# A change to a kernel

A Trainium2 kernel in raw Bass. Each change is traced through the code before it is run; then its result is given, and at the end why.

## The inputs

From the reference program:

~~~python
kernel_name = 'mk_perceiver_d1_seqx_r2_46bd22'
~~~

The reference program's inputs, by name, type and shape:

~~~text
x: float32 [16, 64, 2048]
ctx_4096: float32 [16, 1601, 2048]
L0_xattn_conv_w: float32 [1, 2, 7]
L0_xattn_bn_gamma: float32 [1]
L0_xattn_bn_beta: float32 [1]
L0_attn_wq: float32 [2048, 2048]
L0_attn_wk: float32 [2048, 512]
L0_attn_wv: float32 [2048, 512]
L0_attn_wo: float32 [2048, 2048]
L0_ffn_gate_w: float32 [8, 2048]
L0_ffn_base_w: float32 [2048, 2048]
L0_ffn_base_b: float32 [2048]
L0_ffn_lora_A: float32 [8, 16, 2048]
L0_ffn_lora_B: float32 [8, 2048, 16]
~~~

## The kernel

This version passes the check below. Parts that the changes do not touch are left out, as marked.

~~~python
import numpy as np
import concourse.bass as bass
import concourse.mybir as mybir
F32 = mybir.dt.float32
F32R = mybir.dt.float32r
BF16 = mybir.dt.bfloat16
ALU = mybir.AluOpType
ACT = mybir.ActivationFunctionType
AX = mybir.AxisListType
B, C, L, CM = 16, 64, 2048, 1601
K = 38
NT = 16
HT = 512
HB = 8
EPS = 1e-5
FMAX = 3.4028234663852886e38
TINY = 1e-20
U32 = mybir.dt.uint32
NEG = -1.0e30
C_ONES, C_SHL, C_SHR, C_ID, C_MASK, C_COS, C_SIN, C_TRI, C_SEL, C_IOTA, C_END = 0, 128, 256, 384, 512, 576, 640, 704, 768, 896, 960
# ... lines 21 to 45 left out
class Queues:
    def __init__(self, nc):
        self.nc = nc
        self.q = {n: [] for n in ("vector", "scalar", "gpsimd", "tensor", "sync")}
        self.sem = {n: nc.alloc_semaphore("s_" + n) for n in ("vector", "scalar", "gpsimd", "tensor")}
        self.count = {n: 0 for n in self.sem}
        self.dcount = {}
    def op(self, eng, fn, waits):
        self.count[eng] += 1
        self.q[eng].append((waits, fn, self.sem[eng], 1))
        return (self.sem[eng], self.count[eng])
    def V(self, fn, *w):
        return self.op("vector", fn, w)
    def A(self, fn, *w):
        return self.op("scalar", fn, w)
    def P(self, fn, *w):
        return self.op("gpsimd", fn, w)
    def T(self, fn, *w):
        return self.op("tensor", fn, w)
    def D(self, eng, sem, out, in_, *w):
        self.dcount[sem] = self.dcount.get(sem, 0) + 16
        self.q[eng].append((w, lambda e: e.dma_start(out, in_), sem, 16))
        return (sem, self.dcount[sem])
    def last(self, eng):
        return (self.sem[eng], self.count[eng])
    def emit(self, eng, e):
        seen = {}
        for waits, fn, sem, inc in self.q[eng]:
# ... lines 74 to 79 left out
            fn(e).then_inc(sem, inc)
def build(nc, ctxT, xT, cw, bn, cst_d, rn, wqkv, wo, wl, wb, gw, bb, out):
    Q = Queues(nc)
    V, A, P, T = Q.V, Q.A, Q.P, Q.T
    x1d = nc.dram_tensor("x1d", [128, 2, NT, HT], F32).ap()
    x2d = nc.dram_tensor("x2d", [128, 2, NT, HT], F32).ap()
    base = (nc.sbuf_base + 63) // 64 * 64
    names = [0]
    def at(off, shape, dt=F32):
        names[0] += 1
        return nc.alloc_sbuf_tensor_at(f"t{names[0]}", [128] + shape, dt, offset=base + off)
    KB = 1024
    top = [128 * KB]
    def sb(shape, dt=F32):
        n = 1
        for s in shape:
            n *= s
        n *= 2 if dt == BF16 else 4
        off = top[0]
        top[0] += (n + 31) // 32 * 32
        return at(off, shape, dt)
    def sem(n):
        return nc.alloc_semaphore(n)
    XN = at(0, [2, NT, HT])
    ATH = at(0, [NT, HT], F32R)
    ATL = at(32 * KB, [NT, HT], F32R)
    AF0 = at(0, [NT, HT])
    AF1 = at(32 * KB, [NT, HT])
    XF0 = at(64 * KB, [NT, HT])
    XF1 = at(96 * KB, [NT, HT])
    XL_ = at(64 * KB, [NT, HT], F32R)
    XH_ = at(96 * KB, [NT, HT], F32R)
    AL_ = ATL
    NR = 8
    RS = (CM * 4 + 63) // 64 * 64
    ring = [at(64 * KB + i * RS, [CM]) for i in range(NR)]
# ... lines 116 to 120 left out
    scr = at(o, [CM], BF16); o += 3232
    L4 = at(o, [2, NT, 4])
    dq = [at(o + 256 * y, [NT, 7], BF16) for y in range(2)]
    o += 512
    L2 = at(o, [2, NT, 2]); o += 256
    nT = at(o, [2, 2]); o += 32
    assert o <= 128 * KB, o
    G = ring[0]
# ... lines 129 to 132 left out
    eqb = at(64 * KB + RS + 2 * KB + 256, [64])
    prb = at(64 * KB + RS + 2 * KB + 512, [64])
    tk = at(64 * KB + RS + 2 * KB + 768, [40])
    sm = at(64 * KB + RS + 3 * KB, [16])
    idx = at(64 * KB + RS + 3 * KB + 64, [1], U32)
    fl2 = at(64 * KB + RS + 3 * KB + 128, [4])
# ... lines 139 to 148 stand in the diff
    SB = [sb([HT]) for _ in range(2)]
    PTs = [sb([HT]) for _ in range(2)]
    qr_off = top[0]
    qr = [sb([HT]) for _ in range(2)]
    qs_off = top[0]
    qs = sb([HT])
    t1 = sb([HT])
    raw = [sb([4, 128]) for _ in range(4)]
    wh = [sb([4, 128], F32R) for _ in range(4)]
    wlo = [sb([4, 128], F32R) for _ in range(4)]
    rc = [sb([HT]) for _ in range(2)]
    ev = [sb([HT]) for _ in range(2)]
    assert top[0] - mask_off >= 64 * KB
    cand = at(mask_off, [B, NT, C])
    lsq = [at(mask_off + 60 * KB + 2 * KB * i, [HT]) for i in range(2)]
    gwr = at(mask_off + 56 * KB, [NT, 8])
    cst = sb([C_END])
    Mn = sb([HT])
    Rs = sb([HT])
    r1_off = top[0]
    R1 = sb([HT])
    thr = at(r1_off, [B, NT])
    cut = at(r1_off + KB, [B, NT])
    stat_off = top[0]
    stat = sb([4, B, NT])
    flg = at(stat_off, [B, NT])
    rid = at(stat_off + KB, [B, NT])
    v8 = at(stat_off + 2 * KB, [2, NT, 8])
    cnt = at(stat_off + 3 * KB, [3, 2, NT])
    ins = at(stat_off + 3 * KB + 384, [3, 2, NT], U32)
    identb = at(stat_off + 3 * KB + 768, [128], BF16)
# ... lines 180 to 194 stand in the diff
    PA, PS_, PT, PO = ps[0:3], ps[3], ps[4:6], ps[6:8]
    d_c = sem("d_c"); d_x = [sem("d_x0"), sem("d_x1")]
    d_r = [sem(f"d_r{i}") for i in range(NR)]
    d_w = [sem(f"d_w{i}") for i in range(4)]
    d_xr = [sem("d_xr0"), sem("d_xr1")]
    d_s = sem("d_s"); d_s2 = sem("d_s2"); d_rc = [sem("d_rc0"), sem("d_rc1")]
    d_o = [sem("d_o0"), sem("d_o1")]
    d_ln = sem("d_ln")
    ones = cst[:, C_ONES:C_ONES + 128]
    ident = cst[:, C_ID:C_ID + 128]
    k_c = Q.D("sync", d_c, cst[:, :], cst_d)
    k_c = Q.D("sync", d_c, w16[:, 0:14], cw)
    k_c = Q.D("sync", d_c, w16[:, 14:16], bn)
    k_c = Q.D("sync", d_c, bbs[:, :], bb)
    k_c = Q.D("sync", d_c, gwr[:, :, :], gw)
    k_c = Q.D("sync", d_c, rid[:, :, :], rn.rearrange("p (b t) -> p b t", t=NT))
# ... lines 211 to 215 left out
    def layernorm(x, scratch, bank, waits, bank_free):
        k = V(lambda e: e.tensor_reduce(R1[:, :], over_t(x[:, :, :]), AX.X, ALU.add), *waits)
        k = T(lambda e: e.matmul(bank[:, :], ones, R1[:, :], start=True, stop=True), k, bank_free, k_c)
        k = V(lambda e: e.tensor_scalar(Mn[:, :], bank[:, :], 1.0 / L, None, ALU.mult), k)
        a = V(lambda e: e.tensor_tensor(x[:, 0:11, :], x[:, 0:11, :], bc(Mn[:, :], 11), ALU.subtract), k)
        b = P(lambda e: e.tensor_tensor(x[:, 11:16, :], x[:, 11:16, :], bc(Mn[:, :], 5), ALU.subtract), k)
        k1 = A(lambda e: e.activation(scratch[:, 0:11, :], x[:, 0:11, :], ACT.Square), a)
        k2 = A(lambda e: e.activation(scratch[:, 11:16, :], x[:, 11:16, :], ACT.Square), b)
        k = V(lambda e: e.tensor_reduce(R1[:, :], over_t(scratch[:, :, :]), AX.X, ALU.add), k1, k2)
        k = T(lambda e: e.matmul(bank[:, :], ones, R1[:, :], start=True, stop=True), k)
        k = V(lambda e: e.tensor_scalar(Mn[:, :], bank[:, :], 1.0 / L, EPS, ALU.mult, ALU.add), k)
        bf = k
# ... lines 228 to 235 stand in the diff
        b0 = None
        for h in range(2):
            x = XN[:, h, :, :]
            def total_of(e, x=x):
                for t in range(NT):
                    m = e.matmul(ps[6][:, :], ones, x[:, t, :], start=(t == 0), stop=(t == NT - 1))
                return m
            k = T(total_of, k_x[h], k_c, b0)
            km = A(lambda e: e.activation(Mn[:, :], ps[6][:, :], ACT.Copy, scale=1.0 / L), k,
                   Q.last("gpsimd") if h else None)
            for t in range(NT):
                xt = x[:, t, :]
                k1 = P(lambda e, xt=xt: e.tensor_tensor(xt, xt, Mn[:, :], ALU.subtract), km)
                k2 = P(lambda e, xt=xt, t=t: e.tensor_tensor(lsq[t % 2][:, :], xt, xt, ALU.mult), k1, sq[t % 2])
# ... lines 250 to 262 left out
    NG = B * NT // 2
# ... lines 264 to 267 left out
    freed = [[] for _ in range(NR)]
    kl, kA, kB, kC, kD, kv8 = {}, {}, {}, {}, {}, {}
    kcp = {}
    SHRINK = float(np.float32(1.0) - np.float32(2.0 ** -24))
    k_scr = [None]
    k_thr = V(lambda e: e.memset(thr[:, :, :], FMAX))
    k_cut = V(lambda e: e.memset(cut[:, :, :], float(C)))
    small_free = [[], []]
    def where(n):
        return n // NT % 2, n % NT
    def load(n):
        s = n % NR
        b, t = n // NT, n % NT
# ... lines 281 to 304 stand in the diff
        q = bankn[0] % 6
        bankn[0] += 1
        y, t = where(n)
        k = V(lambda e, m=m, n=n: e.tensor_scalar(Mb[m][:, :], ring[n % NR][:, :], sc_ap, None, ALU.is_gt), kw, mbf[m])
        kc = k
        def fn(e, m=m, q=q):
            for c in range(13):
                w = min(128, CM - 128 * c)
                mm = e.matmul(ps[q][:, 0:w], identb[:, :], Mb[m][:, 128 * c:128 * c + w], start=(c == 0), stop=(c == 12))
            return mm
        k = T(fn, k, bankf[q], k_idb)
        mbf[m] = k
        return q, k, kc, (y, t, step)
    def gather_counts(lst):
        for q, k, _, (y, t, step) in lst:
            k_scr[0] = bankf[q] = A(lambda e, q=q, y=y, t=t, step=step: e.activation(
                scr[:, 0:128], ps[q][:, 0:128], ACT.Copy, accum_out=cnt[:, step, y, t:t + 1]), k, k_scr[0])
        return k_scr[0]
    def narrow(y, t, step, bound, kin, dst, src, half):
        k = V(lambda e: e.tensor_scalar(ins[:, step, y, t:t + 2], cnt[:, step, y, t:t + 2], bound, None, ALU.is_lt), kin)
        V(lambda e: e.tensor_copy(dst, src[:, :, 0:half]))
        k = Q.last("vector")
# ... lines 327 to 342 stand in the diff
        v4, f = v8[:, y, :, 3], flg[:, b, :]
        k = V(lambda e: e.tensor_scalar(i3, cnt[:, 2, y, :], float(K), None, ALU.is_lt), kC[(b + 1) * NT // 2 - 1])
        k = V(lambda e: e.copy_predicated(thr[:, b, :], i1, v4), k)
        k = V(lambda e: e.copy_predicated(thr[:, b, :], i2, L4[:, y, :, 1]), k)
        k = V(lambda e: e.copy_predicated(thr[:, b, :], i3, L2[:, y, :, 0]), k)
        r0, r1 = cnt[:, 0, y, :], cnt[:, 1, y, :]
        e7 = dq[y]
        k = V(lambda e: e.tensor_tensor(f, i1, i2, ALU.mult), k)
        k = V(lambda e: e.tensor_tensor(f, f, i3, ALU.mult), k)
        k = V(lambda e: e.scalar_tensor_tensor(r0, v4, TINY, i1, ALU.is_lt, ALU.mult), k)
        k = V(lambda e: e.tensor_tensor(f, f, r0, ALU.max), k)
        k = V(lambda e: e.tensor_scalar(i1, v4.bitcast(U32), 0x7FFFFF, None, ALU.bitwise_and), k)
        k = V(lambda e: e.tensor_scalar(r0, i1, float(0x7FFFFF), None, ALU.is_equal), k)
        k = V(lambda e: e.tensor_tensor(f, f, r0, ALU.max), k)
        k = V(lambda e: e.tensor_tensor(e7[:, :, :], v8[:, y, :, 0:7], v8[:, y, :, 1:8], ALU.is_equal), k)
        k = V(lambda e: e.tensor_reduce(r1, e7[:, :, :], AX.X, ALU.max), k)
        k = V(lambda e: e.tensor_tensor(f, f, r1, ALU.max), k)
        small_free[y] = [k]
        return k
    bg = ln0()
    k_ln0 = [None]
    next_load = 0
# ... lines 365 to 392 stand in the diff
    rows = ctxT.rearrange("b l c -> (b l) c")
    def chain(e):
        n = [0]
        def do(ins_):
            n[0] += 1
            ins_.then_inc(w_s, 1)
# ... lines 399 to 401 left out
    def pick(e, do):
        do(e.tensor_reduce(fl2[:, 0:1], flf, AX.X, ALU.max))
# ... lines 404 to 409 left out
    def open_rows_v(e):
# ... lines 411 to 419 left out
        with e.While(head):
# ... lines 421 to 430 left out
            do(e.tensor_scalar(sm[:, 1:2], sm[:, 0:1], -1.0, float(K), ALU.mult, ALU.add))
            do(e.tensor_scalar(eqb[:, :], c64[:, :], T38, None, ALU.is_equal))
            do(e.tensor_tensor_scan(prb[:, :], cst[:, C_ONES:C_ONES + C], eqb[:, :], 0.0, ALU.mult, ALU.add))
            do(e.tensor_scalar(eqb[:, :], prb[:, :], sm[:, 1:2], None, ALU.is_le, ALU.add, accum_out=sm[:, 2:3]))
            do(e.tensor_scalar(sm[:, 3:4], sm[:, 2:3], float(C), None, ALU.is_lt))
            do(e.tensor_tensor(fl2[:, 1:2], fl2[:, 1:2], sm[:, 3:4], ALU.max))
            do(e.tensor_scalar(oh[:, :], rif, sm[:, 8:9], None, ALU.is_equal))
            do(e.copy_predicated(thf, oh[:, :], T38.to_broadcast([128, 256])))
            do(e.copy_predicated(ctf, oh[:, :], sm[:, 2:3].to_broadcast([128, 256])))
            do(e.copy_predicated(flf, oh[:, :], sm[:, 11:12].to_broadcast([128, 256])))
            pick(e, do)
# ... lines 442 to 448 stand in the diff
                do(e.tensor_tensor(kf2[:, :, :], cb, tb, ALU.is_equal))
                do(e.tensor_tensor(ke[:, :, :], io, ub, ALU.is_ge))
                do(e.tensor_tensor(ke[:, :, :], ke[:, :, :], kf2[:, :, :], ALU.mult))
                do(e.copy_predicated(cb, ke[:, :, :], sm[:, 10:11].rearrange("p (a n) -> p a n", n=1)
                                     .to_broadcast([128, NT, C])))
            e.sem_clear(w_s)
# ... lines 455 to 468 left out
                .then_inc(d_g, 16)
            e.wait_ge(d_g, 16)
            e.dma_reset(range(d_g.num, d_g.num + 1))
            e.sem_clear(d_g)
            e.sem_inc(gd_s, 1)
        return e.memset(pend_[:, :], 0.0)
# ... lines 475 to 502 stand in the diff
    st = stat[:, :, :, :].rearrange("p f b t -> p (f b) t")
    kk = V(lambda e: e.tensor_copy(Yp[:, :, 3:19], st), k)
    kl = T(lambda e: e.matmul(PA[1][:, 0:192].rearrange("p (g t) -> p g t", t=3), cst[:, C_SHL:C_SHL + 128],
                              st[:, :, 13:16], start=True, stop=True), k)
    kr = T(lambda e: e.matmul(PA[2][:, 0:192].rearrange("p (g t) -> p g t", t=3), cst[:, C_SHR:C_SHR + 128],
                              st[:, :, 0:3], start=True, stop=True), k)
    kl = V(lambda e: e.tensor_copy(Yp[:, :, 0:3], PA[1][:, 0:192].rearrange("p (g t) -> p g t", t=3)), kl)
    k = V(lambda e: e.tensor_copy(Yp[:, :, 19:22], PA[2][:, 0:192].rearrange("p (g t) -> p g t", t=3)), kr)
    Zf = Z[:, :, :].rearrange("p s (b t) -> p (s b) t", t=NT)
    for ch in range(2):
        for tap in range(7):
            src = Yp[:, ch * 32:ch * 32 + 32, tap:tap + 16]
# ... lines 515 to 519 left out
    def total(src, col):
        k1 = V(lambda e: e.tensor_reduce(sc[:, col + 2:col + 4], src, AX.X, ALU.add), k)
        k2 = T(lambda e: e.matmul(PA[1][:, 0:2], ones, sc[:, col + 2:col + 4], start=True, stop=True), k1)
# ... lines 523 to 527 left out
    k = total(Zt[:, :, :], 4)
    k = V(lambda e: e.tensor_scalar(sc[:, 8:10], sc[:, 4:6], EPS, None, ALU.add), k)
    k = A(lambda e: e.activation(sc[:, 10:12], sc[:, 8:10], ACT.Sqrt), k)
    k = V(lambda e: e.reciprocal(sc[:, 12:14], sc[:, 10:12]), k)
    for s in range(2):
        k = V(lambda e, s=s: e.tensor_scalar(Z[:, s, :], Z[:, s, :], sc[:, 12 + s:13 + s], w16[:, 14:15],
                                             ALU.mult, ALU.mult), k)
    k = V(lambda e: e.tensor_scalar(Z[:, :, :], Z[:, :, :], w16[:, 15:16], 0.0, ALU.add, ALU.max), k)
    k = A(lambda e: e.activation(Zt[:, :, :], Z[:, :, :], ACT.Exp, scale=-1.0), k)
    k = V(lambda e: e.tensor_scalar(Zt[:, :, :], Zt[:, :, :], 1.0, None, ALU.add), k)
    k = V(lambda e: e.reciprocal(A12[:, :, :], Zt[:, :, :]), k)
# ... lines 539 to 568 stand in the diff
        r, s = n % 4, n % NH_
        k = Q.D("sync", d_w[r], raw[r][:, 0:nk, :], src, wst["raw"][r])
        rr, hh, ll = raw[r][:, 0:nk, :], wh[s][:, 0:nk, :], wlo[s][:, 0:nk, :]
        k = A(lambda e: e.activation(hh, rr, ACT.Copy), k, wst["wf"][s])
        k = P(lambda e: e.tensor_tensor(ll, rr, hh.bitcast(F32), ALU.subtract), k, wst["wf"][s])
        wst["raw"][r] = k
        return s, k
    pend = []
    def order(items):
        for it in items:
            pend.append(it)
    AHEAD = 2
    ready = []
# ... lines 582 to 588 stand in the diff
        while steps:
            if next(steps[0], 1) == 1:
                steps.pop(0)
            else:
                return
    def project(X, xk, extra=None, hooks={}, x3=None):
# ... lines 595 to 597 left out
        XHx, XLx = X
        total_ = 4 + (1 if extra else 0)
        for c in range(total_):
# ... lines 601 to 603 left out
            def fn(e, c=c, s=s, nk=nk):
                for q in range(nk):
                    kt = 4 * c + q
                    xh, xl = (XHx[:, kt, :], XLx[:, kt, :]) if c < 4 else (extra[0][:, :], extra[1][:, :])
                    e.matmul(bank[:, :], wh[s][:, q, :], xl, start=(c == 0 and q == 0), stop=False)
                    e.matmul(bank[:, :], wlo[s][:, q, :], xh, start=False, stop=False)
                    m = e.matmul(bank[:, :], wh[s][:, q, :], xh, start=False, stop=(c == total_ - 1 and q == nk - 1))
                return m
# ... lines 612 to 619 left out
    def wblock(w, nb, extra=False):
        src = w[nb]
# ... lines 622 to 626 left out
        for _ in range(n):
            yield
        yield from gen
    def ln_load(dst, src, waits):
        ln_wait[:] = [Q.D("sync", d_ln, dst, src, *waits)]
        for _ in range(8):
            yield
    ln_wait = []
    def ln_steps(x, sq, hi, lo_, wait, out_):
        bank, free = PT[0], st_["PT"][0]
        def reduce_t(src, w):
            for c in range(2):
                cs = slice(256 * c, 256 * c + 256)
                k = V(lambda e, cs=cs: e.tensor_reduce(R1[:, cs], over_t(src[:, :, cs]), AX.X, ALU.add), *(w or ln_wait))
                yield
            w[:] = [k]
        w = [wait] if wait else []
        yield from reduce_t(x, w)
        k = T(lambda e: e.matmul(bank[:, :], ones, R1[:, :], start=True, stop=True), w[0], free)
        yield
        k = V(lambda e: e.tensor_scalar(Mn[:, :], bank[:, :], 1.0 / L, None, ALU.mult), k)
        ks = []
        for c in range(4):
            k1 = V(lambda e, c=c: e.tensor_tensor(x[:, 4 * c:4 * c + 4, :], x[:, 4 * c:4 * c + 4, :],
                                                  bc(Mn[:, :], 4), ALU.subtract), k)
            yield
            ks.append(A(lambda e, c=c: e.activation(sq[:, 4 * c:4 * c + 4, :], x[:, 4 * c:4 * c + 4, :],
                                                    ACT.Square), k1))
        w = [ks[-1]]
        yield
        yield from reduce_t(sq, w)
        k = T(lambda e: e.matmul(bank[:, :], ones, R1[:, :], start=True, stop=True), w[0])
        yield
        k = V(lambda e: e.tensor_scalar(Mn[:, :], bank[:, :], 1.0 / L, EPS, ALU.mult, ALU.add), k)
        st_["PT"][0] = k
        k = A(lambda e: e.activation(R1[:, :], Mn[:, :], ACT.Sqrt), k)
        yield
        k = V(lambda e: e.reciprocal(Rs[:, :], R1[:, :]), k)
        for c in range(5):
            if c < 4:
                k1 = V(lambda e, c=c: e.tensor_tensor(x[:, 4 * c:4 * c + 4, :], x[:, 4 * c:4 * c + 4, :],
                                                      bc(Rs[:, :], 4), ALU.mult), k)
                k2 = A(lambda e, c=c: e.activation(hi[:, 4 * c:4 * c + 4, :], x[:, 4 * c:4 * c + 4, :], ACT.Copy), k1)
            if c > 0:
                out_[:] = [V(lambda e, c=c - 1: e.tensor_tensor(lo_[:, 4 * c:4 * c + 4, :], x[:, 4 * c:4 * c + 4, :],
                                                                hi[:, 4 * c:4 * c + 4, :].bitcast(F32),
                                                                ALU.subtract), kp)]
            kp = k2
            yield
    maskc = cst[:, C_MASK:C_MASK + 64].rearrange("p (a n) -> p a n", a=1).to_broadcast([128, 8, 64])
    swap = [i ^ 1 for i in range(32)]
    def rope(dst, bank, k, dst_free):
        cosb = cst[:, C_COS:C_COS + 64].rearrange("p (a n) -> p a n", a=1).to_broadcast([128, 8, 64])
        sinb = cst[:, C_SIN:C_SIN + 64].rearrange("p (a n) -> p a n", a=1).to_broadcast([128, 8, 64])
        def v3(ap):
            return ap.rearrange("p (a n) -> p a n", n=64)
        a = V(lambda e: e.stream_shuffle(qs[:, :], bank[:, :], swap), k, rope_free[0])
        b_ = V(lambda e: e.tensor_tensor(v3(t1[:, :]), v3(bank[:, :]), cosb, ALU.mult), k, rope_free[0])
        c = P(lambda e: e.tensor_tensor(v3(qs[:, :]), v3(qs[:, :]), sinb, ALU.mult), a)
        d = P(lambda e: e.tensor_tensor(dst, t1[:, :], qs[:, :], ALU.add), b_, c, dst_free)
# ... lines 687 to 693 stand in the diff
            for bb_ in range(HB):
                for hf in range(2):
                    r = slice(64 * hf, 64 * hf + 64)
                    c = slice(64 * bb_, 64 * bb_ + 64)
                    m = e.matmul(PS_[r, c], qr[s][r, c], kT[r, j, c], start=True, stop=True)
            return m
        k = T(fn, kq, kk_, st_["S"])
        st_["qr"][s] = k
        p3 = SB[s][:, :].rearrange("p (a n) -> p a n", n=64)
        s3 = PS_[:, :].rearrange("p (a n) -> p a n", n=64)
        b0 = 16 + s * 32
        k = V(lambda e: e.scalar_tensor_tensor(p3, s3, 0.125, maskc, ALU.mult, ALU.add), k, st_["SB"][s])
# ... lines 706 to 714 left out
    def transpose_p(i, tok):
        s = i % 2
        def fn(e):
            for pr in range(4):
                m = e.transpose(PT[s][:, pr * 128:pr * 128 + 128], SB[s][:, pr * 128:pr * 128 + 128], ident)
            return m
# ... lines 721 to 725 left out
    def times_v(i, tok, kv, at_free):
        j, s = i // 4, i % 2
        def fn(e):
            for bb_ in range(HB):
                pr, r = bb_ // 2, slice(64 * (bb_ % 2), 64 * (bb_ % 2) + 64)
                for hf in range(2):
                    m = e.matmul(PO[bb_ % 2][64 * hf:64 * hf + 64, 64 * pr:64 * pr + 64],
                                 Vt[r, pr, (2 * j + hf) * 64:(2 * j + hf) * 64 + 64],
                                 PTs[s][r, pr * 128 + 64 * hf:pr * 128 + 64 * hf + 64], start=True, stop=True)
            return m
        k = T(fn, tok, kv, st_["O"])
        st_["PTs"][s] = k
        for z in range(2):
            hi = ATH[:, i, :].rearrange("p (a z n) -> p z a n", z=2, n=64)[:, z]
            lo_ = ATL[:, i, :].rearrange("p (a z n) -> p z a n", z=2, n=64)[:, z]
            src = PO[z][:, 0:256].rearrange("p (a n) -> p a n", n=64)
            a = A(lambda e, hi=hi, src=src: e.activation(hi, src, ACT.Copy), k, at_free)
            b_ = V(lambda e, hi=hi, lo_=lo_, src=src: e.tensor_tensor(lo_, src, hi.bitcast(F32), ALU.subtract), a)
        st_["O"] = b_
        return b_
    def qkv_attention(X, xk, region_free, at_free):
# ... lines 747 to 752 left out
        def vturn(j, kx):
            def fn(e):
                for tb in range(4):
                    m = e.transpose(PT[j % 2][:, tb * 128:tb * 128 + 128], SB[j % 2][:, tb * 128:tb * 128 + 128], ident)
                return m
# ... lines 758 to 764 left out
        for j in range(4):
            i, bank, k = project(X, xk, hooks={1: [lambda: vturn(*vt)]} if vt else {})
            kx = V(lambda e, j=j, bank=bank: e.tensor_copy(SB[j % 2][:, :], bank[:, :]), k, st_["SB"][j % 2], region_free)
# ... lines 768 to 770 left out
        last = [None]
# ... lines 772 to 777 left out
        for i in range(16):
            hooks = {0: [], 1: [], 2: []}
            if i == 0:
                hooks[0].append(lambda: vturn(*vt))
            if i >= 2:
                hooks[0].append(lambda i=i: turn(i - 2))
            if i >= 1:
                hooks[1].append(lambda i=i: score(i - 1))
            if i >= 2:
                hooks[2].append(lambda i=i: mul(i - 2))
            pi, bank, k = project(X, xk, hooks=hooks)
            kq[i], bf_ = rope(qr[i % 2][:, :], bank, k, st_["qr"][i % 2] or region_free)
            pa_free[pi] = bf_
# ... lines 791 to 798 stand in the diff
            stores.pop(0)()
    def wo_half(h, X, tail, last):
# ... lines 801 to 807 stand in the diff
            pa_free[i] = k
            rc_free[s] = k
            def store(s=s, nb=nb, k=k):
                ev_free[s] = Q.D("sync", d_o[s], x2d[:, h, nb, :], ev[s][:, :], k)
            stores.append(store)
        flush()
        return list(ev_free), k
    trib = cst[:, C_TRI:C_TRI + 64].rearrange("p (c j) -> p c j", j=8)
    def gate_steps(X, xk, need, out_):
        XHx, XLx = X
        g = Zg
# ... lines 819 to 838 stand in the diff
        for tb in range(4):
            lj = g[:, tb * 8:tb * 8 + 8].rearrange("p (a j) -> p a j", a=1).to_broadcast([128, 8, 8])
            lc = g[:, tb * 8:tb * 8 + 8].rearrange("p (c a) -> p c a", a=1).to_broadcast([128, 8, 8])
            k = V(lambda e, tb=tb, lj=lj, lc=lc: e.tensor_tensor(G4[:, tb, :, :], lj, lc, ALU.is_gt), k)
            k = V(lambda e, tb=tb, lj=lj, lc=lc: e.tensor_tensor(H4[:, tb, :, :], lj, lc, ALU.is_equal), k)
            k = V(lambda e, tb=tb: e.tensor_tensor(H4[:, tb, :, :], H4[:, tb, :, :], trib, ALU.mult), k)
        k = V(lambda e: e.tensor_tensor(g[:, 32:288], g[:, 32:288], g[:, 288:544], ALU.add), k)
        k = V(lambda e: e.tensor_reduce(g[:, 288:320], G4.rearrange("p a c j -> p (a c) j"), AX.X, ALU.add), k)
        k = V(lambda e: e.tensor_scalar(g[:, 288:320], g[:, 288:320], 2.0, None, ALU.is_lt), k)
        l3 = lg.rearrange("p (a c) -> p a c", c=8)
        k = V(lambda e: e.tensor_reduce(g[:, 320:324], l3, AX.X, ALU.max), k)
# ... lines 850 to 874 left out
    def ffn_half(h, X, xk, x2k, kg, low):
        i, bank, kp = project(X, [xk])
        kp = V(lambda e, bank=bank: e.tensor_tensor(t2[:, :], bank[:, :], t2[:, :], ALU.mult), kp, kg)
        pa_free[i] = kp
        a = A(lambda e: e.activation(low[0][:, :], t2[:, :], ACT.Copy), kp)
        kl_ = V(lambda e: e.tensor_tensor(low[1][:, :], t2[:, :], low[0][:, :].bitcast(F32), ALU.subtract), a)
        for nb in range(16):
            s = rcn[0] % 2
            rcn[0] += 1
            kr_ = Q.D("sync", d_rc[s], rc[s][:, :], x2d[:, h, nb, :], rc_free[s], *x2k)
# ... lines 885 to 896 left out
    for h in range(2):
        for nb in qkv_order:
            order(wblock(wqkv, nb))
        for nb in range(16):
            order(wblock(wo, nb))
    for h in range(2):
        order([(wl[:, 4 * c:4 * c + 4, :], 4) for c in range(4)])
        for nb in range(16):
            order(wblock(wb, nb, True))
    def finish():
        while steps:
            step()
# ... lines 909 to 918 stand in the diff
    ks2, kwo = wo_half(0, AX2, tail, last)
    finish()
    kxd2, tail, last = qkv_attention(XX, r1, None, kwo)
    steps.append(later(4, ln_load(XF0[:, :, :], x2d[:, 0, :, :], [*ks2, kxd2])))
    steps.append(ln_steps(XF0, XF1, XH_, XL_, None, r2))
    steps.append(later(8, gate_steps(XX, r2, last, g1)))
    ks3, kwo2 = wo_half(1, AX2, tail, last)
    finish()
    steps.append(later(10, ln_load(AF1[:, :, :], x2d[:, 1, :, :], [*ks3, kwo2])))
    steps.append(ln_steps(AF1, AF0, ATH, ATL, None, r3))
# ... lines 929 to 933 left out
    with nc.Block() as block:
        @block.sync
        def _(e):
            Q.emit("sync", e)
        @block.scalar
        def _(e):
            Q.emit("scalar", e)
        @block.gpsimd
        def _(e):
            Q.emit("gpsimd", e)
        @block.vector
        def _(e):
            Q.emit("vector", e)
        @block.tensor
        def _(e):
# ... lines 949 to 983 left out
    got = r.results[0]["out"]
    return np.ascontiguousarray(got.transpose(1, 3, 0, 2)).reshape(B, C, L)
~~~

## The check

Each version is built for the chip and then run in the instruction-level simulator with its race detector on. The run must end, and the outputs must be finite and agree with the reference within bounds. A version can fail by a data race, a semaphore race, a deadlock, NaN or inf, wrong values, a read of memory that it has not written, or a refusal by the build. The simulator fills memory that was never written with NaN and refuses most reads of bytes that still belong to an earlier tile.

## Change 1, to the kernel above

~~~diff
--- before.py
+++ after.py
@@ -139,10 +139,10 @@
     flu = at(64 * KB + RS + 3 * KB + 192, [2], U32)
     ke = at(64 * KB + 2 * RS, [NT, C], U32)
     kf2 = at(64 * KB + 3 * RS, [NT, C])
-    crc = [at(64 * KB + i * 4 * KB, [NT, C]) for i in range(2)]
-    sbc = [at(72 * KB + i * 4 * KB, [NT, C]) for i in range(2)]
-    jnk = at(80 * KB, [C])
-    Yp = at(88 * KB, [4 * B, 22])
+    crc = [at(96 * KB + i * 4 * KB, [NT, C]) for i in range(2)]
+    sbc = [at(104 * KB + i * 4 * KB, [NT, C]) for i in range(2)]
+    jnk = at(112 * KB, [C])
+    Yp = at(113 * KB, [4 * B, 22])
     mask_off = top[0]
     kT = sb([4, HT])
     Vt = sb([4, HT])
@@ -180,15 +180,15 @@
     lgh = at(stat_off, [HT], F32R)
     lgl = at(stat_off + 2 * KB, [HT], F32R)
     t2 = at(qs_off, [HT])
-    gwh = sb([NT, 8], F32R)
-    gwl = sb([NT, 8], F32R)
+    ggf = sb([16 * NT + 112], F32R)
+    gg = ggf[:, 0:16 * NT].rearrange("p (t a n) -> p t a n", a=2, n=8)
     bbs = sb([NT])
     w16 = sb([16])
-    sc = sb([160])
+    sc = sb([80])
     assert top[0] <= nc.sbuf_usable_end - base, top[0]
-    Z = at(88 * KB + 4 * B * 22 * 4, [2, 256])
-    Zt = at(88 * KB + 4 * B * 22 * 4 + 2048, [2, 256])
-    A12 = at(88 * KB + 4 * B * 22 * 4 + 4096, [2, 256])
+    Z = at(113 * KB + 4 * B * 22 * 4, [2, 256])
+    Zt = at(113 * KB + 4 * B * 22 * 4 + 2048, [2, 256])
+    A12 = at(113 * KB + 4 * B * 22 * 4 + 4096, [2, 256])
     Dm = stat[:, 0, :, :]
     A2 = stat[:, 1, :, :]
     ps = [nc.alloc_psum_tensor(f"ps{i}", [128, 512], F32) for i in range(8)]
@@ -228,8 +228,9 @@
         k = A(lambda e: e.activation(R1[:, :], Mn[:, :], ACT.Sqrt), k)
         k = V(lambda e: e.reciprocal(Rs[:, :], R1[:, :]), k)
         return k, bf
-    kgh = A(lambda e: e.activation(gwh[:, :, :], gwr[:, :, :], ACT.Copy), k_c)
-    k_gw = V(lambda e: e.tensor_tensor(gwl[:, :, :], gwr[:, :, :], gwh[:, :, :].bitcast(F32), ALU.subtract), kgh)
+    kgh = A(lambda e: e.activation(gg[:, :, 0, :], gwr[:, :, :], ACT.Copy), k_c)
+    kgh = A(lambda e: e.activation(ggf[:, 16 * NT:], cst[:, 0:112], ACT.Copy), k_c)
+    k_gw = V(lambda e: e.tensor_tensor(gg[:, :, 1, :], gwr[:, :, :], gg[:, :, 0, :].bitcast(F32), ALU.subtract), kgh)
     k_idb = V(lambda e: e.tensor_copy(identb[:, :], ident), k_c)
     def ln0():
         sq = [None, None]
@@ -281,24 +282,21 @@
         kl[n] = Q.D("sync", d_r[s], ring[s][:, :], ctxT[b].rearrange("(p t) c -> p t c", t=NT)[:, t, :], *freed[s])
     def cand_copy(n):
         b, t = n // NT, n % NT
-        kcp[n] = P(lambda e, n=n, b=b, t=t: e.tensor_copy(cand[:, b, t, :], ring[n % NR][:, 0:C]), kl[n],
-                   k_gw if b >= 14 else None, k_ln0[0] if b == 15 else None)
+        kcp[n] = P(lambda e, n=n, b=b, t=t: e.tensor_copy(cand[:, (b + 8) % 16, t, :], ring[n % NR][:, 0:C]), kl[n],
+                   k_gw if b == 6 else None, k_ln0[0] if b == 7 else None)
     def stage_a(g):
         for n in (2 * g, 2 * g + 1):
             y, t = where(n)
-            if t == 0:
-                for w in small_free[y]:
-                    pass
             k = V(lambda e, n=n, y=y, t=t: e.max(v8[:, y, t, :], ring[n % NR][:, 0:C]), kl[n], *small_free[y])
         y, t = where(2 * g)
-        k = V(lambda e, y=y, t=t, g=g: e.tensor_scalar(nT[:, g % 2, :], v8[:, y, t:t + 2, 3], TINY, -1.0,
-                                                       ALU.max, ALU.mult), k, kA.get(g - 2))
-        for n in (2 * g, 2 * g + 1):
-            y, t = where(n)
-            k_scr[0] = A(lambda e, n=n, y=y, t=t, g=g: e.activation(
-                scr[:, :], ring[n % NR][:, :], ACT.Sign, bias=nT[:, g % 2, n % 2:n % 2 + 1], scale=SHRINK,
-                accum_out=cnt[:, 0, y, t:t + 1]), k, k_scr[0])
-        kA[g] = k_scr[0]
+        return V(lambda e, y=y, t=t, g=g: e.tensor_scalar(nT[:, g % 2, :], v8[:, y, t:t + 2, 3], TINY, -1.0,
+                                                          ALU.max, ALU.mult), k, kA.get(g - 2))
+    def signs(g, u, k):
+        n = 2 * g + u
+        y, t = where(n)
+        kA[g] = k_scr[0] = A(lambda e, n=n, y=y, t=t, g=g: e.activation(
+            scr[:, :], ring[n % NR][:, :], ACT.Sign, bias=nT[:, g % 2, n % 2:n % 2 + 1], scale=SHRINK,
+            accum_out=cnt[:, 0, y, t:t + 1]), k, k_scr[0])
     def count(n, step, sc_ap, kw):
         m = mbn[0] % 3
         mbn[0] += 1
@@ -327,16 +325,23 @@
         w = ins[:, step, y, t:t + 2].rearrange("p (a n) -> p a n", n=1).to_broadcast([128, 2, half])
         return V(lambda e: e.copy_predicated(dst, w, src[:, :, half:2 * half]), k)
     cB, cC = {}, {}
-    def stage_b(g):
+    def narrow_b(g):
         y, t = where(2 * g)
-        k = narrow(y, t, 0, 2.0 * K - CM - 1.0, kA[g], L4[:, y, t:t + 2, :], v8[:, y, t:t + 2, :], 4)
-        cB[g] = [count(n, 1, L4[:, y, n % NT, 1:2], k) for n in (2 * g, 2 * g + 1)]
-    def stage_c(g):
+        return narrow(y, t, 0, 2.0 * K - CM - 1.0, kA[g], L4[:, y, t:t + 2, :], v8[:, y, t:t + 2, :], 4)
+    def count_b(g, u, k):
+        n = 2 * g + u
+        y, t = where(n)
+        cB[g, u] = count(n, 1, L4[:, y, t, 1:2], k)
+    def narrow_c(g):
         y, t = where(2 * g)
-        k = narrow(y, t, 1, float(K), kB[g], L2[:, y, t:t + 2, :], L4[:, y, t:t + 2, :], 2)
-        cC[g] = [count(n, 2, L2[:, y, n % NT, 0:1], k) for n in (2 * g, 2 * g + 1)]
-        for i, n in enumerate((2 * g, 2 * g + 1)):
-            freed[n % NR] = [cC[g][i][2], kcp[n]]
+        return narrow(y, t, 1, float(K), kB[g], L2[:, y, t:t + 2, :], L4[:, y, t:t + 2, :], 2)
+    def count_c(g, u, k):
+        n = 2 * g + u
+        y, t = where(n)
+        cC[g, u] = count(n, 2, L2[:, y, t, 0:1], k)
+        freed[n % NR] = [cC[g, u][2], kcp[n]]
+        if n + NR < B * NT:
+            load(n + NR)
     def stage_d(b):
         y = b % 2
         i1, i2, i3 = (ins[:, s_, y, :] for s_ in range(3))
@@ -365,28 +370,51 @@
     for n in range(NR):
         load(n)
     next_load = NR
+    sx = [0]
+    def sum_xn():
+        for hc in range(2 * C):
+            h, c = hc // C, hc % C
+            src = XN[:, h, :, :].rearrange("p t (b c) -> p c b t", c=C)[:, c]
+            dst = ps[6][:, 128 * h:128 * h + 128].rearrange("p (b t) -> p b t", t=NT)
+            k_sx[0] = T(lambda e, dst=dst, src=src, c=c: e.matmul(dst, cst[:, C_ID:C_ID + 128], src, start=(c == 0),
+                                                                  stop=(c == C - 1)), k_ln0[0])
+            if c % 4 == 3:
+                yield
+    k_sx = [None]
+    sxg = None
     for i in range(NG + 3):
         if i < NG:
-            stage_a(i)
+            ka_ = stage_a(i)
             cand_copy(2 * i)
             cand_copy(2 * i + 1)
+            signs(i, 0, ka_)
+        if bg is None and i % 2 and sxg is not None:
+            next(sxg, 1)
         for _ in range(2):
             if bg is not None and next(bg, 1) == 1:
                 bg = None
                 k_ln0[0] = Q.last("gpsimd")
+                sxg = sum_xn()
         if 1 <= i <= NG:
-            stage_b(i - 1)
+            kn = narrow_b(i - 1)
+            count_b(i - 1, 0, kn)
+            gather_counts([cB[i - 1, 0]])
+        if i < NG:
+            signs(i, 1, ka_)
         if 2 <= i <= NG + 1:
-            stage_c(i - 2)
-            for n in (2 * (i - 2), 2 * (i - 2) + 1):
-                if n + NR < B * NT:
-                    load(n + NR)
+            kc_ = narrow_c(i - 2)
+            count_c(i - 2, 0, kc_)
+            count_c(i - 2, 1, kc_)
         if 1 <= i <= NG:
-            kB[i - 1] = gather_counts(cB[i - 1])
+            count_b(i - 1, 1, kn)
         if 2 <= i <= NG + 1:
-            kC[i - 2] = gather_counts(cC[i - 2])
+            kC[i - 2] = gather_counts([cC[i - 2, 0], cC[i - 2, 1]])
+        if 1 <= i <= NG:
+            kB[i - 1] = gather_counts([cB[i - 1, 1]])
         if i >= 3 and (i - 3) % 8 == 7:
             k_d = stage_d((i - 3) // 8)
+    for _ in sxg:
+        pass
     k_srch = k_d
     k_scp = Q.last("gpsimd")
     f_s, h_s, g_s, gd_s, w_s = sem("f_s"), sem("h_s"), sem("g_s"), sem("gd_s"), sem("w_s")
@@ -442,7 +470,7 @@
         with e.If(e.value_load(flu[0:1, 1:2])):
             do = chain(e)
             for b in range(B):
-                cb = cand[:, b, :, :]
+                cb = cand[:, (b + 8) % 16, :, :]
                 tb = thr[:, b, :].rearrange("p (t a) -> p t a", a=1).to_broadcast([128, NT, C])
                 ub = cut[:, b, :].rearrange("p (t a) -> p t a", a=1).to_broadcast([128, NT, C])
                 io = cst[:, C_IOTA:C_IOTA + C].rearrange("p (a c) -> p a c", a=1).to_broadcast([128, NT, C])
@@ -475,28 +503,31 @@
     d_g = sem("d_g")
     k_open = V(open_rows_v, k_srch, k_scr[0], k_scp, Q.last("tensor"))
     k_pool = P(open_rows_p)
+    k_xrA = Q.D("sync", d_xr[0], XF0[:, :, :], xT[:, 0, :, :], k_open, k_pool)
     cb_free = [None, None]
     k_st = []
     for b in range(B):
         y = b % 2
         xb = XN[:, b // HB, :, (b % HB) * C:(b % HB) * C + C]
-        cb = cand[:, b, :, :]
+        cb = cand[:, (b + 8) % 16, :, :]
         tb = thr[:, b, :].rearrange("p (t a) -> p t a", a=1).to_broadcast([128, NT, C])
         k = V(lambda e, cb=cb, tb=tb: e.tensor_tensor(cb, cb, tb, ALU.is_ge), k_open, k_pool)
-        k1 = P(lambda e, xb=xb, cb=cb, y=y: e.tensor_tensor(crc[y][:, :, :], cb, xb, ALU.mult), k, *(cb_free[y] or []))
-        k2 = P(lambda e, xb=xb, y=y: e.tensor_tensor(sbc[y][:, :, :], xb, crc[y][:, :, :], ALU.subtract), k1)
+        k1 = (V if b % 4 == 3 else P)(lambda e, xb=xb, cb=cb, y=y: e.tensor_tensor(crc[y][:, :, :], cb, xb, ALU.mult),
+                                      k, *(cb_free[y] or []))
+        k2 = P(lambda e, xb=xb, y=y: e.tensor_tensor(sbc[y][:, :, :], xb, crc[y][:, :, :], ALU.subtract), k1,
+               *(cb_free[y] or []))
         for t in range(NT):
             ka = A(lambda e, b=b, y=y, t=t: e.activation(jnk[:, :], crc[y][:, t, :], ACT.Copy,
                                                          accum_out=stat[:, 2, b, t:t + 1]), k1, k_scr[0])
             k_scr[0] = ka
         k_st.append((b, y, k1, k2, ka))
-        if b >= 1 or b == B - 1:
-            for (b_, y_, k1_, k2_, ka_) in ([k_st[b - 1]] if b < B - 1 else k_st[b - 1:]):
-                V(lambda e, b=b_, y=y_: e.tensor_reduce(stat[:, 0, b, :], crc[y][:, :, :], AX.X, ALU.max), k1_)
-                V(lambda e, b=b_, y=y_: e.tensor_reduce(stat[:, 1, b, :], sbc[y][:, :, :], AX.X, ALU.max), k2_)
-                k_cs = V(lambda e, b=b_, y=y_: e.tensor_reduce(stat[:, 3, b, :], sbc[y][:, :, :], AX.X, ALU.add), k2_)
-                cb_free[y_] = [k_cs, ka_]
+        for (b_, y_, k1_, k2_, ka_) in (k_st[b - 1:b] if b >= 1 else []) + (k_st[b:] if b == B - 1 else []):
+            V(lambda e, b=b_, y=y_: e.tensor_reduce(stat[:, 0, b, :], crc[y][:, :, :], AX.X, ALU.max), k1_)
+            k_cs = V(lambda e, b=b_, y=y_: e.tensor_reduce(stat[:, 1, b, :], sbc[y][:, :, :], AX.X, ALU.max), k2_)
+            cb_free[y_] = [k_cs, ka_]
     k_cs2 = k_scr[0]
+    k_cs = V(lambda e: e.tensor_tensor(stat[:, 3, :, :], ps[6][:, 0:256].rearrange("p (b t) -> p b t", t=NT),
+                                       stat[:, 2, :, :], ALU.subtract), k_sx[0], k_cs2)
     Y4 = Yp[:, :, :].rearrange("p (f b) t -> p f b t", f=4)
     k = V(lambda e: e.tensor_scalar(stat[:, 2, :, :], stat[:, 2, :, :], 1.0 / C, C / K, ALU.mult, ALU.mult), k_cs, k_cs2)
     k = V(lambda e: e.tensor_scalar(stat[:, 3, :, :], stat[:, 3, :, :], 1.0 / C, C / (C - K), ALU.mult, ALU.mult), k)
@@ -539,30 +570,80 @@
     k = V(lambda e: e.tensor_tensor(Dm, A12[:, 0, :].rearrange("p (b t) -> p b t", t=NT),
                                     A12[:, 1, :].rearrange("p (b t) -> p b t", t=NT), ALU.subtract), k)
     k_g = V(lambda e: e.tensor_copy(A2, A12[:, 1, :].rearrange("p (b t) -> p b t", t=NT)), k)
-    k_xr = [Q.D("sync", d_xr[h], (XF0, XF1)[h][:, :, :], xT[:, h, :, :], k_g) for h in range(2)]
-    k_x1 = []
-    adds = []
-    for b in range(B):
+    def gated(b, eng=P):
         h = b // HB
-        xr = (XF0, XF1)[h][:, :, (b % HB) * C:(b % HB) * C + C]
         xb = XN[:, h, :, (b % HB) * C:(b % HB) * C + C]
-        dm = Dm[:, b, :].rearrange("p (t a) -> p t a", a=1).to_broadcast([128, NT, C])
-        a2 = A2[:, b, :].rearrange("p (t a) -> p t a", a=1).to_broadcast([128, NT, C])
-        u = cand[:, b, :, :]
-        k = V(lambda e, u=u, dm=dm: e.tensor_tensor(u, u, dm, ALU.mult), k_g)
-        k = V(lambda e, u=u, a2=a2: e.tensor_tensor(u, u, a2, ALU.add), k)
-        k = P(lambda e, u=u, xb=xb: e.tensor_tensor(u, u, xb, ALU.mult), k)
-        adds.append((u, xr, k, h))
-        if b > 0 or b == B - 1:
-            for lu, lx, lk, lh in adds[:len(adds) if b % HB == HB - 1 else -1]:
-                kx = V(lambda e, lu=lu, lx=lx: e.tensor_tensor(lx, lx, lu, ALU.add), lk, k_xr[lh])
-            adds = adds[len(adds):] if b % HB == HB - 1 else adds[-1:]
-        if b % HB == HB - 1:
-            k_x1.append(kx)
-    k_sx1 = [Q.D("sync", d_s, x1d[:, h, :, :], (XF0, XF1)[h][:, :, :], k_x1[h]) for h in range(2)]
-    k_sx1 = k_sx1[1]
+        u = cand[:, (b + 8) % 16, :, :]
+        nt = NT // 2
+        dm = Dm[:, b, nt:].rearrange("p (t a) -> p t a", a=1).to_broadcast([128, NT - nt, C])
+        a2 = A2[:, b, nt:].rearrange("p (t a) -> p t a", a=1).to_broadcast([128, NT - nt, C])
+        for t in range(nt):
+            ka = A(lambda e, t=t: e.activation(u[:, t, :], u[:, t, :], ACT.Identity, scale=Dm[:, b, t:t + 1],
+                                               bias=A2[:, b, t:t + 1]), k_g)
+        k = V(lambda e: e.tensor_tensor(u[:, nt:, :], u[:, nt:, :], dm, ALU.mult), k_g)
+        k = V(lambda e: e.tensor_tensor(u[:, nt:, :], u[:, nt:, :], a2, ALU.add), k)
+        return u, P(lambda e: e.tensor_tensor(u, u, xb, ALU.mult), k, ka)
+    def pair(x, q):
+        return x[:, :, 128 * q:128 * q + 128]
+    def bcp(ap, q):
+        return ap[:, 128 * q:128 * q + 128].rearrange("p (a n) -> p a n", a=1).to_broadcast([128, NT, 128])
+    def sums(src, q, k):
+        def fn(e):
+            for t in range(NT):
+                m = e.matmul(ps[q][:, 0:128], ones, src[:, t, 128 * q:128 * q + 128], start=(t == 0), stop=(t == NT - 1))
+            return m
+        return T(fn, *k)
+    gt_, kx1, kst, kc1, kr1, kl1_ = {}, {}, {}, {}, {}, {}
+    d_sp = [sem(f"d_sp{q}") for q in range(4)]
+    for i in range(4 + 3):
+        if i < 4:
+            for b in (2 * i, 2 * i + 1):
+                gt_[b] = gated(b)
+        if 1 <= i < 5:
+            q = i - 1
+            for b in (2 * q, 2 * q + 1):
+                u, k = gt_[b]
+                x = XF0[:, :, b * C:b * C + C]
+                kx1[q] = V(lambda e, u=u, x=x: e.tensor_tensor(x, x, u, ALU.add), k, k_xrA)
+            kst[q] = Q.D("sync", d_sp[q], pair(x1d[:, 0, :, :], q), pair(XF0, q), kx1[q])
+            k = sums(XF0, q, [kx1[q]])
+            km = A(lambda e, q=q: e.activation(Mn[:, 128 * q:128 * q + 128], ps[q][:, 0:128], ACT.Copy,
+                                               scale=1.0 / L), k)
+        if 2 <= i < 6:
+            q = i - 2
+            k = V(lambda e, q=q: e.tensor_tensor(pair(XF1, q), pair(XF0, q), bcp(Mn, q), ALU.subtract), kms[q])
+            k = A(lambda e, q=q: e.activation(pair(AF0, q), pair(XF1, q), ACT.Square), k)
+            k = sums(AF0, q, [k])
+            k_sqd = k
+            k = V(lambda e, q=q: e.tensor_scalar(Rs[:, 128 * q:128 * q + 128], ps[q][:, 0:128], 1.0 / L, EPS,
+                                                 ALU.mult, ALU.add), k)
+            k = A(lambda e, q=q: e.activation(Rs[:, 128 * q:128 * q + 128], Rs[:, 128 * q:128 * q + 128], ACT.Sqrt), k)
+            kr1[q] = V(lambda e, q=q: e.reciprocal(Rs[:, 128 * q:128 * q + 128], Rs[:, 128 * q:128 * q + 128]), k)
+        if 1 <= i < 5:
+            kms = kms if i > 1 else {}
+            kms[i - 1] = km
+        if 3 <= i:
+            q = i - 3
+            k = V(lambda e, q=q: e.tensor_tensor(pair(XF1, q), pair(XF1, q), bcp(Rs, q), ALU.mult), kr1[q])
+            k = A(lambda e, q=q: e.activation(pair(XL_, q), pair(XF1, q), ACT.Copy), k, kst[q])
+            kl1_[q] = (V if q == 3 else P)(lambda e, q=q: e.tensor_tensor(
+                pair(XH_, q), pair(XF1, q), pair(XL_, q).bitcast(F32), ALU.subtract), k)
+    r1 = [kl1_[3], kl1_[2]]
+    k_x1A = kx1[3]
+    k_pa = [kr1[0], kr1[1], kr1[2]]
+    k_p3 = kr1[3]
+    k_xrB = Q.D("sync", d_xr[1], AF0[:, :, :], xT[:, 1, :, :], k_sqd, gt_[HB - 1][1])
+    prev = None
+    for b in range(HB, B + 1):
+        cur = gated(b) if b < B else None
+        if prev:
+            u, k = prev
+            x = AF0[:, :, (b - 1 - HB) * C:(b - HB) * C]
+            k_x1B = V(lambda e, u=u, x=x: e.tensor_tensor(x, x, u, ALU.add), k, k_xrB)
+        prev = cur
+    k_sx1 = Q.D("sync", d_s, x1d[:, 1, :, :], AF0[:, :, :], k_x1B)
     NH_ = len(wh)
-    wst = {"n": 0, "raw": [k_x1[1]] * 4, "wf": [k_x1[1]] * NH_}
+    wst = {"n": 0, "raw": [k_x1A] * 4, "wf": [k_x1A] * NH_}
     def chunk(src, nk):
         n = wst["n"]
         wst["n"] += 1
@@ -582,7 +663,7 @@
     def feed():
         while pend and len(ready) < AHEAD + 1:
             ready.append(chunk(*pend.pop(0)))
-    pa_free = [None] * 3
+    pa_free = list(k_pa)
     pan = [0]
     steps = []
     def step():
@@ -687,7 +768,7 @@
         rope_free[0] = d
         return d, b_
     rope_free = [None]
-    st_ = {"S": None, "PT": [None] * 2, "O": None, "SB": [None] * 2, "PTs": [None] * 2, "qr": [None] * 2}
+    st_ = {"S": k_p3, "PT": [None] * 2, "O": None, "SB": [None] * 2, "PTs": [None] * 2, "qr": [None] * 2}
     def qk_scores(i, kq, kk_):
         j, s = i // 4, i % 2
         def fn(e):
@@ -791,8 +872,8 @@
         tail = {0: [lambda: turn(14), lambda: score(15)], 1: [lambda: mul(14)], 2: [lambda: turn(15), lambda: mul(15)]}
         return k, tail, last
     rcn = [0]
-    rc_free = [k_x1[1]] * 2
-    ev_free = [k_x1[1]] * 2
+    rc_free = [k_x1A] * 2
+    ev_free = [k_x1A] * 2
     stores = []
     def flush():
         while stores:
@@ -801,7 +882,7 @@
         for nb in range(16):
             s = rcn[0] % 2
             rcn[0] += 1
-            kr_ = Q.D("sync", d_rc[s], rc[s][:, :], x1d[:, h, nb, :], rc_free[s], k_sx1)
+            kr_ = Q.D("sync", d_rc[s], rc[s][:, :], x1d[:, h, nb, :], rc_free[s], k_sx1, *kst.values())
             hk = {c: f + [flush] * (c == 0) for c, f in tail.items()} if nb == 0 else {0: [flush]}
             i, bank, k = project(X, [last[0]], hooks=hk, x3=last)
             k = V(lambda e, s=s, bank=bank: e.tensor_tensor(ev[s][:, :], bank[:, :], rc[s][:, :], ALU.add), k, kr_, ev_free[s])
@@ -819,20 +900,28 @@
         b1 = PT[1]
         while not xk:
             yield
-        for tb in range(4):
-            def fn(e, tb=tb):
-                for kt in range(16):
-                    xh = XHx[:, kt, tb * 128:tb * 128 + 128]
-                    xl = XLx[:, kt, tb * 128:tb * 128 + 128]
-                    o_ = b1[:, tb * 8:tb * 8 + 8]
-                    e.matmul(o_, xl, gwh[:, kt, :], start=(kt == 0), stop=False)
-                    e.matmul(o_, xh, gwl[:, kt, :], start=False, stop=False)
-                    m = e.matmul(o_, xh, gwh[:, kt, :], start=False, stop=(kt == 15))
-                return m
-            k = T(fn, xk[0], k_gw, st_["PT"][1])
+        def fn(e, c):
+            for kt in range(4 * c, 4 * c + 4):
+                w = ggf[:, 16 * kt:16 * kt + 128]
+                e.matmul(b1[:, :], w, XLx[:, kt, :], start=(kt == 0), stop=False)
+                m = e.matmul(b1[:, :], w, XHx[:, kt, :], start=False, stop=(kt == 15))
+            return m
+        for c in range(4):
+            k = T(lambda e, c=c: fn(e, c), xk[0], k_gw, st_["PT"][1])
             yield
+        k = V(lambda e: e.tensor_copy(t2[0:16, :], b1[0:16, :]), k, need[0])
+        yield
+        def turn_g(e):
+            for tb in range(4):
+                m = e.transpose(b1[:, tb * 16:tb * 16 + 16], t2[0:16, tb * 128:tb * 128 + 128], ident[0:16, 0:16])
+            return m
+        k = T(turn_g, k)
+        yield
         lg = g[:, 0:32]
-        k = V(lambda e: e.tensor_copy(lg, b1[:, 0:32]), k, need[0])
+        b3 = b1[:, 0:64].rearrange("p (a n) -> p a n", n=16)
+        l3_ = lg.rearrange("p (a n) -> p a n", n=8)
+        k = V(lambda e: e.tensor_copy(l3_, b3[:, :, 0:8]), k)
+        k = V(lambda e: e.tensor_tensor(l3_, l3_, b3[:, :, 8:16], ALU.add), k)
         st_["PT"][1] = k
         G4 = g[:, 32:288].rearrange("p (a c j) -> p a c j", c=8, j=8)
         H4 = g[:, 288:544].rearrange("p (a c j) -> p a c j", c=8, j=8)
@@ -909,10 +998,8 @@
     low = [(lgh, lgl), (at(mask_off, [HT], F32R), at(mask_off + 2 * KB, [HT], F32R))]
     XX = (XH_, XL_)
     AX2 = (ATH, ATL)
-    r1, r2, r3, g1, g2 = [], [], [], [], []
-    for _ in ln_steps(XF0, AF0, XH_, XL_, k_sx1, r1):
-        pass
-    kxd, tail, last = qkv_attention(XX, r1, k_x1[1], k_x1[1])
+    r2, r3, g1, g2 = [], [], [], []
+    kxd, tail, last = qkv_attention((XL_, XH_), r1, k_x1B, k_sx1)
     r1 = []
     steps.append(later(4, ln_load(XF0[:, :, :], x1d[:, 1, :, :], [k_sx1, kxd])))
     steps.append(ln_steps(XF0, XF1, XH_, XL_, None, r1))
~~~

### Trace

1. Hunks in order.
   - `crc`, `sbc`, `jnk`, `Yp` move to 96-113 KB and `Z`, `Zt`, `A12` follow.
   - `gwh`/`gwl` become `ggf`, and `sc` shrinks to 80.
   - `kgh`/`k_gw` fill `gg` and a 112-column tail.
   - `cand` is indexed by `(b + 8) % 16`.
   - `stage_a`/`b`/`c` are split, and `sum_xn` is added on `ps[6]`.
   - The statistics drop the `sbc` sum; some `crc` products go to V.
   - Gating and the first layernorm become a four-pair pipeline with `d_sp`, `AF0` and `k_xrB`.
   - `pa_free`, `st_["S"]`, `rc_free`, `ev_free` and the `wo_half` waits change.
   - The gate matmul is transposed, and the first attention takes `(XL_, XH_)`.

2. Space. From 128 KB the sized tiles to `ev` take 64 KB, giving 196608. Then `cst` 3840, `Mn`+`Rs`+`R1` 6144, `stat` 4096, `ggf` 368*4 = 1472, `bbs` 64, `w16` 64 and `sc` 320 make 16000. The total is 212608 against 212992 (208 KiB), less any rounded base. The old total was 1024 for the weights and 640 for `sc`, so 212480; growth is 128 bytes, with about 200 left. `sc` has `b0 = 16 + s * 32`, at most 48, and the stride of 32 ends at 80. The writes in lines 706-714 are left out; the stride of 32 fits.

3. Moved scratch. `RS` is 6464, so the ring ends at 64 KB + 51712, about 114.5 KB, and the masks and `scr` follow. `crc` at 96 KB to `A12`, ending 113 KB + 11776 = 124.5 KB, overlay ring slots, masks and `scr`. Their first writes follow `k_open`, which waits `k_srch, k_scr[0], k_scp, Q.last("tensor")`. V, A, P and T users are all covered.

4. `k_xrA` loads `XF0` (64-96 KB) while statistics run. Does anything of the row opening still live there? `G`, `sm`, `ke` and `kf2` do, but it waits `k_open` and `k_pool`, the last V and P instructions of that phase. `crc` has left this range. Closed.

5. `cand` slots. b=6 now takes slot 14 (56-60 KB, where `gwr` is) and b=7 slot 15 (60-64 KB, `lsq`). The waits moved to `b == 6` and `b == 7`. `k_ln0[0]` must be set when `cand_copy(112)` is traced, at i=56, after 112 pulls of `ln0`. Two halves with 16 tokens in a few passes is about 70 yields; lines 250-262 are left out, so the exact count is not visible. `k_gw` follows both `kgh` copies, and the V subtraction is the last reader of `gwr`. The printed readers in the predicate hunk and the statistics use the same index.

6. Search order. `narrow_b(i-1)` uses `kA[i-1]`, set by `signs(i-1, 1)` in the previous trip. `kB[g]` is the gather of `cB[g, 1]`, later on A than that of `cB[g, 0]`, and `narrow_c(g)` runs one trip later. Each trip makes four counts (b0, c0, c1, b1) over six banks, and all four are gathered by the trip's end, so `bankf[q]` is current. `count_c` sets `freed` before `load(n + NR)`; at i=2 it loads 8 and 9, used at i=4. The A sign read of the slot precedes the gather behind `kB`, hence the V count named in `freed`.

7. `sum_xn`. For h=0, c=0..63 the group writes columns 0-127 of `ps[6]`, then h=1 writes 128-255. Does the second start damage the first group? The Trainium skill's page on PSUM says `first_mm` clears bits, not data, over the bank; the first group is finished, so its data stays. Column 128h + 16b + t matches `stat[:, 3, :, :]`. The operation gives total minus chosen sum, which is the old sum of `sbc`. `k_cs` waits `k_sx[0]` and `k_cs2`. T waits `k_ln0[0]`, which covers the last P operation of the layernorm.

8. Statistics. For b=3 V writes `crc[1]`: it waits `cb_free[1]` from b=1, whose `k_cs` waited `k2_`, so P has finished reading, and `ka_` covers A. `jnk` writes are chained by `k_scr`.

9. Gating. A writes tokens 0-7 of `u` in place and V tokens 8-15, both after `k_g`; P waits `k` and `ka`. `k_g` follows the reductions, which waited `k1`, so the old readers of `cand` are done.

10. Pair pipeline, q=0 first trip: `kx1[0]` at i=1 waits both P products in turn. `Square` writes `pair(AF0, 0)`, which is `XN[:, 0, :, 0:128]`; its readers are products b=0,1, behind `kx1[0]`, and those before `k_g`. Other pairs have other columns. `kms[0]`, stored at i=1, is read at i=2. `ps[0]` is rewritten after A read it, since the V subtraction waits `kms`.

11. Last trip, q=3: A writes `pair(XL_, 3)` over `XF0`; `kst[3]` covers the store, and the chain through `kr1[3]` covers T and V. `XH_` is written over `XF1` in place. `r1` names V for q=3 and P for q=2, P's count covering 0 and 1. Whether `project` waits on every entry is in left-out lines; the calls pass lists such as `[last[0]]`.

12. `k_xrB` overwrites 0-32 KB after `k_sqd` (T's last square sum) and `gt_[7]`. Products 8-15 read `XN[:, 1]` at 32-64 KB, untouched. `ATH` waits `k_sx1`, behind `k_x1B`, so both halves are free.

13. Early weights. `raw`, `wh`, `wlo`, `rc`, `ev` lie at 32-64 KB of the mask region, slots 8-15, batches 0-7; `k_x1A` follows all their adds. `kT` to `t1` are slots 0-7 and need `k_x1B`, passed as `region_free`; `SB` waits it, and `qs` is written by V after it waits for a projection whose weight DMAs sync issues behind the `k_sx1` store, which waits `k_x1B`. Banks 0-2 wait `kr1`, bank 3 `k_p3`. `wo_half` reads `x1d` behind `k_sx1` and all of `kst`. `d_sp[q]` each counts one DMA.

14. Gate. For kt=15 the weight slice is 240:368, inside 368; the tail is filled before `k_gw`. Rows 0-7 hold `gwh` products and 8-15 `gwl` products. The group spans four yields in `PT[1]`; `step` finishes one generator before the next, and this order puts it past the tail's transposes. `t2` waits `need[0]`; four [16,128] transposes land at 16 columns each, and the two halves are added. The transpose waits V's read. Legal shapes.

15. Outside the row opening, every wait names an operation queued earlier, so no cycle forms among these. The riskiest access is the weight DMA into old `cand` slots, closed by `"raw": [k_x1A] * 4`; the unseen parts are the yield count of `ln0` and the handling of `xk`. A pass is forecast.

Verdict before the run: it passes the check (chance of passing: 80 in 100).

### Result

The version passed the check.

## Why change 1 passed

A near version was refused by the build:

~~~text
AssertionError: matmul: the stationary operand (lhsT) lowers to [[256, 128], [0, 8], [1, 16]], which must be a [K, M] pattern with exactly one free dimension (got 3 dims including the partition dim); slice or rearrange lhsT so its free dims merge (the compiler back end: "RHS AP can only have one free dimension")
  line 1034, in _: Q.emit("tensor", e)
  line 80, in emit: fn(e).then_inc(sem, inc)
  line 908, in <lambda>: k = T(lambda e, c=c: fn(e, c), xk[0], k_gw, st_["PT"][1])
  line 904, in fn: e.matmul(b1[:, :], w, XLx[:, kt, :], start=(kt == 0), stop=False)
~~~

From that version to this one:

~~~diff
--- before.py
+++ after.py
@@ -181,8 +181,9 @@
     lgl = at(stat_off + 2 * KB, [HT], F32R)
     t2 = at(qs_off, [HT])
-    gg = sb([NT, 2, 8], F32R)
+    ggf = sb([16 * NT + 112], F32R)
+    gg = ggf[:, 0:16 * NT].rearrange("p (t a n) -> p t a n", a=2, n=8)
     bbs = sb([NT])
     w16 = sb([16])
-    sc = sb([160])
+    sc = sb([80])
     assert top[0] <= nc.sbuf_usable_end - base, top[0]
     Z = at(113 * KB + 4 * B * 22 * 4, [2, 256])
@@ -229,4 +230,5 @@
         return k, bf
     kgh = A(lambda e: e.activation(gg[:, :, 0, :], gwr[:, :, :], ACT.Copy), k_c)
+    kgh = A(lambda e: e.activation(ggf[:, 16 * NT:], cst[:, 0:112], ACT.Copy), k_c)
     k_gw = V(lambda e: e.tensor_tensor(gg[:, :, 1, :], gwr[:, :, :], gg[:, :, 0, :].bitcast(F32), ALU.subtract), kgh)
     k_idb = V(lambda e: e.tensor_copy(identb[:, :], ident), k_c)
@@ -901,5 +903,5 @@
         def fn(e, c):
             for kt in range(4 * c, 4 * c + 4):
-                w = gg[:, kt, :, :].rearrange("p (r a) n -> p r (a n)", r=1).to_broadcast([128, 8, 16])
+                w = ggf[:, 16 * kt:16 * kt + 128]
                 e.matmul(b1[:, :], w, XLx[:, kt, :], start=(kt == 0), stop=False)
                 m = e.matmul(b1[:, :], w, XHx[:, kt, :], start=False, stop=(kt == 15))
~~~

The easiest place to break is the gate's stationary operand. The near version built it as `gg[:, kt, :, :].rearrange("p (r a) n -> p r (a n)", r=1).to_broadcast([128, 8, 16])`, eight repeats of 16 columns. The message shows it lowered to `[[256, 128], [0, 8], [1, 16]]` and states the deciding rule: lhsT is a [K, M] pattern with "exactly one free dimension". A step of 0 over 8 cannot merge with a step of 1 over 16.

This version takes `w = ggf[:, 16 * kt:16 * kt + 128]`, 128 adjacent columns with a single free step. Columns 0-15 are the two weight halves of `kt`. The other 112 only fill output rows 16-127, which the copy from `b1[0:16, :]` never reads.

From kt = 9 the slice passes column 256, and at kt = 15 it is 240:368, so 112 extra columns must exist and be written. `ggf = sb([16 * NT + 112], F32R)` provides them and the copy of `cst[:, 0:112]` fills them. `k_gw` waits for that copy, and the matmul waits for `k_gw`.

The larger tile costs 1472 bytes against 1024. Cutting `sc` from 640 to 320 bytes leaves a net growth of 128, to a final `top[0]` of 212608 bytes.

On a chip. No chip run of this version is shown, and a pass in the simulator leaves that open.

The trace in hindsight. The forecast was right. Step 14 came nearest to the deciding place: its slice 240:368 inside 368 and the tail filled before `k_gw` both recount correctly. Its "Legal shapes" was asserted without testing the stationary operand's free dimensions, the very point on which the near version was refused.

Step 2 recounts to 212608, with about 200 bytes left; its fit of `sc` rests on left-out writes. Step 5 guessed "about 70 yields" for `ln0`, and step 11 left open how `project` waits on `xk`. The pass settles both doubts for the simulator only: no race was reported over slots 14 and 15 or over the first layernorm's output.

To carry over. When a matmul's stationary operand is widened by a broadcast or rearrange, check that its free dimensions merge into one. When a plain overlapping slice replaces it, check that the last trip's extra columns exist and are written first.
